# A change to a kernel

A Trainium2 kernel in Tile. Each change is traced through the code before it is run; then its result is given, and at the end why.

## The inputs

From the reference program:

~~~python
kernel_name = 'mk_flamingo_gated_d4_seqx_r4_de1ee5'
~~~

The reference program's inputs, by name, type and shape:

~~~text
x: float32 [8, 256, 256]
ctx_1024: float32 [8, 256, 256]
mask_Bx1xSxS2_ik1: int32 [8, 1, 256, 256]
g_xattn: float32 [4]
g_ffn: float32 [4]
L0_ffn_routing_token: float32 [256]
L0_ffn_light_gamma: float32 [256]
L0_ffn_light_w1: float32 [256, 128]
L0_ffn_light_b1: float32 [128]
L0_ffn_light_w2: float32 [128, 256]
L0_ffn_light_b2: float32 [256]
L0_ffn_heavy_gamma: float32 [256]
L0_ffn_heavy_w1: float32 [256, 1024]
L0_ffn_heavy_b1: float32 [1024]
L0_ffn_heavy_w2: float32 [1024, 256]
L0_ffn_heavy_b2: float32 [256]
L1_xattn_Wq: float32 [256, 256]
L1_xattn_bq: float32 [256]
L1_xattn_Wk: float32 [256, 256]
L1_xattn_bk: float32 [256]
L1_xattn_Wv: float32 [256, 256]
L1_xattn_bv: float32 [256]
L1_xattn_Wo: float32 [256, 256]
L1_xattn_bo: float32 [256]
L1_ffn_Wr: float32 [256, 8]
L1_ffn_W1: float32 [8, 256, 1024]
L1_ffn_b1: float32 [8, 1024]
L1_ffn_W2: float32 [8, 1024, 256]
L1_ffn_b2: float32 [8, 256]
L2_xattn_W_q: float32 [256, 256]
L2_xattn_W_k: float32 [256, 256]
L2_xattn_W_v: float32 [256, 256]
L2_xattn_W_o: float32 [256, 256]
L2_xattn_b_o: float32 [256]
L2_ffn_norm_weight: float32 [256]
L2_ffn_gate_w: float32 [8, 256]
L2_ffn_w1: float32 [8, 512, 256]
L2_ffn_b1: float32 [8, 512]
L2_ffn_w2: float32 [8, 256, 512]
L2_ffn_b2: float32 [8, 256]
L3_xattn_Wq: float32 [256, 256]
L3_xattn_bq: float32 [256]
L3_xattn_Wkv: float32 [256, 512]
L3_xattn_bkv: float32 [512]
L3_xattn_Wo: float32 [256, 256]
L3_xattn_bo: float32 [256]
L3_ffn_w1: float32 [1024, 256]
L3_ffn_conv_w: float32 [1024, 1, 3]
L3_ffn_conv_b: float32 [1024]
L3_ffn_w2: float32 [256, 1024]
~~~

## The kernel

This version passes the check below. Parts that the changes do not touch are left out, as marked.

~~~python
from contextlib import ExitStack
from functools import partial
import concourse.bass as bass
import concourse.tile as tile
from concourse import mybir
from concourse.masks import make_identity
from concourse._compat import with_exitstack
F32 = mybir.dt.float32
BF16 = mybir.dt.bfloat16
F16 = mybir.dt.float16
I32 = mybir.dt.int32
AF = mybir.ActivationFunctionType
ALU = mybir.AluOpType
AX = mybir.AxisListType
P = 128
B, S, D = 8, 256, 256
NH, DK = 16, 16
T = B * S
NT = T // P
DC = D // P
BLK = 512
TPB = 4
NE = 8
NTL = 2 * T // P + NE - 1
USED = 36
TPE = T // P
NEG = -(2.0**100)
EARLY = 2
LAG, FIRST = 17, 14
AHEAD, VLAG = 3, 1
QP = (0, 1, 0, 1, 2, 0, 1)
KP = (0, 1, 1, 0, 0, 2, 2)
RND = 12582912.0
@with_exitstack
def kernel_body(ctx: ExitStack, tc: tile.TileContext, a: dict, out: bass.AP):
    nc = tc.nc
    const = ctx.enter_context(tc.tile_pool(name="const", bufs=1))
    xpool = ctx.enter_context(tc.tile_pool(name="xpool", bufs=1))
    awpool = ctx.enter_context(tc.tile_pool(name="awpool", bufs=1))
    keep = ctx.enter_context(tc.tile_pool(name="keep", bufs=1))
    work = ctx.enter_context(tc.tile_pool(name="work", bufs=2))
    small = ctx.enter_context(tc.tile_pool(name="small", bufs=4))
    ps_s = ctx.enter_context(tc.tile_pool(name="ps_s", bufs=3, space=bass.MemoryType.PSUM))
    ps_t = ctx.enter_context(tc.tile_pool(name="ps_t", bufs=2, space=bass.MemoryType.PSUM))
    ps_o = ctx.enter_context(tc.tile_pool(name="ps_o", bufs=1, space=bass.MemoryType.PSUM))
    ps_m = ctx.enter_context(tc.tile_pool(name="ps_m", bufs=2, space=bass.MemoryType.PSUM))
    dram = ctx.enter_context(tc.tile_pool(name="dram", bufs=1, space=bass.MemoryType.DRAM))
    def bank(pool, tag, name):
        return pool.tile([P, 512], F32, tag=tag, name=name)
    x = []
    for b in range(B):
        for i in range(2):
            t = 2 * b + i
            xt = xpool.tile([P, D], F32, tag=f"x{t}", name=f"x{t}")
            x.append(xt)
    ident = const.tile([P, P], F32, tag="ident", name="ident")
    make_identity(nc, ident)
    ones = const.tile([P, P], F32, tag="ones", name="ones")
    nc.vector.memset(ones, 1.0)
    identb = const.tile([P, P], BF16, tag="identb", name="identb")
    nc.vector.tensor_copy(identb, ident)
    onesb = const.tile([P, P], BF16, tag="onesb", name="onesb")
    nc.vector.memset(onesb, 1.0)
    nhalf = const.tile([P, 2, TPB], F32, tag="nhalf", name="nhalf")
    nc.gpsimd.memset(nhalf, -0.5)
    HC = P // DK
    em8i = const.tile([P, NE], I32, tag="em8i", name="em8i")
    nc.gpsimd.iota(em8i, [[1, NE]], base=-NE, channel_multiplier=0)
    em8 = const.tile([P, NE], F32, tag="em8", name="em8")
    nc.vector.tensor_copy(em8, em8i)
    ioti = const.tile([P, P], I32, tag="ioti", name="ioti")
    nc.gpsimd.iota(ioti, [[1, P]], base=0, channel_multiplier=0)
    iot = const.tile([P, P], F32, tag="iot", name="iot")
    nc.vector.tensor_copy(iot, ioti)
    prowi = const.tile([P, 1], I32, tag="prowi", name="prowi")
    nc.gpsimd.iota(prowi, [[0, 1]], base=0, channel_multiplier=1)
    prow = const.tile([P, 1], F32, tag="prow", name="prow")
    nc.vector.tensor_copy(prow, prowi)
    before = const.tile([P, P], F32, tag="before", name="before")
    nc.vector.tensor_scalar(before, iot, prow, None, ALU.is_gt)
    tokidi = const.tile([P, NT], I32, tag="tokidi", name="tokidi")
    nc.gpsimd.iota(tokidi, [[P, NT]], base=0, channel_multiplier=1)
    tokid = const.tile([P, NT], F32, tag="tokid", name="tokid")
    nc.vector.tensor_copy(tokid, tokidi)
    erow = const.tile([P, NE], F32, tag="erow", name="erow")
    qrow = const.tile([P, 1], F32, tag="qrow", name="qrow")
# ... lines 87 to 90 left out
    graw = const.tile([P, 8], F32, tag="graw", name="graw")
    nc.scalar.dma_start(graw[:, 0:4], a["g_xattn"].partition_broadcast(P))
    nc.scalar.dma_start(graw[:, 4:8], a["g_ffn"].partition_broadcast(P))
    tg = const.tile([P, 8], F32, tag="tg", name="tg")
    nc.scalar.activation(tg, graw, AF.Tanh)
    def load(name, shape, src):
        t = const.tile(shape, F32, tag=name, name=name)
        nc.scalar.dma_start(t, src)
        return t
    def row(name):
        t = small.tile([1, D], F32, tag="row", name=f"row_{name}", bufs=1)
        nc.scalar.dma_start(t, a[name].rearrange("(o n) -> o n", o=1))
        return t
    def pin(ins):
        return tc.keep_in_program_order(ins)
    def stats(tiles, name, again=None, hold=False):
        n = len(tiles)
        st = small.tile([P, TPB, 6], F32, tag="lnst", name=f"lnst_{name}")
        mv = small.tile([P, TPB, 2], F32, tag="lnmv", name=f"lnmv_{name}")
        for i, t in enumerate(tiles):
            nc.vector.bn_stats(st[:, i, :], x[t])
            nc.vector.bn_aggr(mv[:, i, :], st[:, i, :])
        k = 1 if again is None else 2
        ve = small.tile([P, 2, TPB], F32, tag="rsv", name=f"rsv_{name}")[:, :k, :n]
        nc.vector.tensor_scalar(ve[:, 0, :], mv[:, :n, 1], 1e-5, None, ALU.add)
        if again is not None:
            nc.vector.reciprocal(ve[:, 1, :], ve[:, 0, :])
            nc.vector.tensor_tensor(ve[:, 1, :], ve[:, 1, :], mv[:, :n, 1], ALU.mult)
            nc.vector.tensor_scalar(ve[:, 1, :], ve[:, 1, :], again[0], None, again[1])
        rs = small.tile([P, 2, TPB], F32, tag="rsr", name=f"rsr_{name}")[:, :k, :n]
# ... lines 121 to 124 left out
    def apply(dst, t, st, i):
        nc.vector.tensor_scalar(
            dst, x[t], st[0][:, i, 0:1], st[1][:, i : i + 1], ALU.subtract, ALU.mult
        )
    NS = len(QP)
    NR = NS * DK
    ctxT = []
    def mm(out, lhsT, rhs, start, stop):
        pin(nc.tensor.matmul(
            out, lhsT=lhsT, rhs=rhs, start=start, stop=stop, skip_group_check=True
        ))
    def turn(out, in_, idn):
        pin(nc.tensor.transpose(out, in_, idn))
    def split(dst, src, tmp, engine):
        engine.tensor_copy(dst[0], src)
        engine.tensor_tensor(tmp, src, dst[0], ALU.subtract)
        engine.tensor_copy(dst[1], tmp)
        engine.tensor_tensor(dst[2], tmp, dst[1], ALU.subtract)
    kkeep = [
        keep.tile([P, HC, DC, S], BF16, tag=f"ks{k}", name=f"kstack_{k}") for k in range(EARLY)
    ]
    vkeep = [
        keep.tile([P, 2, NH, 2 * DK], F32, tag=f"va{k}", name=f"va_{k}") for k in range(EARLY)
    ]
    def ones_of(engine, ks, va):
        nc.sync.dma_start(
            ks[NR : NR + 3].rearrange("r h c s -> r (h c s)"), onesb[: 3 * HC * DC * S // P]
        )
        engine.memset(va[:, :, :, DK : DK + 1], 1.0)
        engine.memset(va[:, :, :, DK + 1 :], 0.0)
    def attention(layers):
# ... lines 156 to 158 left out
        def setup(l):
            y = lay[l] = {"bq": None, "bk": None}
            for n in "qkvo":
                w = awpool.tile([P, DC, D], F32, tag=f"w{n}", name=f"w{n}{l}")
# ... lines 163 to 172 left out
        def bias(l):
            y = lay[l]
            bo, bv = y["bo"], y["bv"]
            pb = bank(ps_m, "m", f"pgb{l}")[:, :D]
            if bv is not None:
                for c in range(DC):
                    bvb = keep.tile([P, P], F32, tag="bvb", name=f"bvb{l}_{c}", bufs=2)
                    nc.vector.tensor_copy(bvb, bv[:, c : c + 1].to_broadcast([P, P]))
                    mm(pb, bvb, y["o"][:, c, :], c == 0, False)
            mm(pb, ones[0:1, :], bo, bv is None, True)
            y["gb"] = keep.tile([P, D], F32, tag="gb", name=f"gb{l}")
            nc.vector.tensor_scalar(y["gb"], pb, tg[:, l : l + 1], None, ALU.mult)
        def first(p, s, j, c=None, scale=1.0, bias=None):
            n = f"{s}{layers[0]}_{j}"
            if not c:
                ops[j, s] = (
                    keep.tile([P, 3, DC * S], BF16, tag="pc", name=f"pc_{n}", bufs=2),
                    keep.tile([P, DC * S], F32, tag="res", name=f"res_{n}", bufs=2),
# ... lines 191 to 194 left out
            if c is None:
                p = p.rearrange("p c s -> p (c s)")
            if bias is not None:
                nc.scalar.activation(pc, p, AF.Identity, bias=bias)
                nc.vector.scalar_tensor_tensor(r, p, bias, pc, ALU.add, ALU.subtract)
# ... lines 200 to 205 left out
        def stack(s, j, c=None, quick=False):
            n = f"{s}{layers[0]}_{j}"
            pc, r = ops[j, s]
            st = stacks[s][j % 3]
            if c is not None:
                cols = slice(c * S, (c + 1) * S)
                pc, r, st = pc[:, :, cols], r[:, cols], st[:, :, c, :]
# ... lines 213 to 217 left out
            dr = dram.tile([3, P, w], BF16, tag=f"{s}dr{w}", name=f"dr_{n}_{c}", bufs=2)
            engines = [nc.sync] if c is None else [nc.sync, nc.scalar]
            hold = pin if layers[0] == 0 and j == 0 else lambda d: d
            hold(engines[0].dma_start(dr.rearrange("i p n -> p i n"), pc))
            rows = dr.rearrange("i (d h) n -> (i d) h n", h=HC)
            part, k = QP if s == "q" else KP, 0
            while k < NS:
                e = k + 1
                while e < NS and part[e] == part[e - 1] + 1:
                    e += 1
                hold(engines[k % len(engines)].dma_start(
                    st[k * DK : e * DK], rows[part[k] * DK : (part[e - 1] + 1) * DK]
                ))
                k = e
            return stacks[s][j % 3]
        lead = layers[0] > 0
        def prep(j, l, b):
            n = f"{l}_{b}"
            o = ops[j] = {"l": l, "b": b}
            def begin():
                if l == 0 and j < EARLY:
                    ones_of(nc.vector, stacks["k"][j], vas[j])
                o["nm"] = pool.tile([P, 2, NH], F32, tag="nm", name=f"nm_{n}", bufs=3)
            def ones_own():
                ones_of(nc.gpsimd, stacks["k"][j], vas[j])
            def context():
                hold = pin if j < 2 else lambda d: d
                cx = pool.tile([P, 2, D], F32, tag="cx", name=f"cx_{n}", bufs=1)
                hold(nc.sync.dma_start(cx, a["ctx_1024"][b].rearrange("(i p) d -> p i d", p=P)))
                for i in range(2):
                    hold(nc.sync.dma_start(x[2 * b + i], a["x"][b, i * P : (i + 1) * P, :]))
                mk = pool.tile([P, 2, S], I32, tag="mk", name=f"mk_{n}", bufs=1)
# ... lines 250 to 252 left out
                o["bias"] = pool.tile([P, 2, S], BF16, tag="mb", name=f"mb_{n}", bufs=3)
                nc.vector.tensor_scalar(o["bias"], mk, 0.0, NEG, ALU.is_equal, ALU.mult)
                o["cx"] = cx
            def contextT():
                cT = xpool.tile([P, DC, S], F32, tag=f"ctxT{b}", name=f"ctxT{b}")
                pt = bank(ps_m, "m", f"pc_{n}").rearrange("p (c s) -> p c s", c=DC)
                for i in range(2):
                    for c in range(DC):
# ... lines 261 to 268 left out
            def contextV():
                for i in range(2):
                    for c in range(DC):
                        nc.gpsimd.tensor_copy(
                            vas[j % 3][:, i, c * HC : (c + 1) * HC, 0:DK],
                            o["cx"][:, i, c * P : (c + 1) * P].rearrange("p (d h) -> p h d", h=HC),
                        )
            def biasT():
                pb = bank(ps_m, "m", f"pmb_{n}").bitcast(BF16)[:, : 2 * S]
                pb = pb.rearrange("p (j q) -> p j q", j=2)
                for i in range(2):
                    for j in range(2):
                        turn(
                            pb[:, j, i * P : (i + 1) * P],
                            o["bias"][:, i, j * P : (j + 1) * P], identb,
                        )
                o["biasT"] = pool.tile([P, 2, S], BF16, tag="mbT", name=f"mbT_{n}", bufs=3)
                nc.scalar.copy(o["biasT"], pb)
            def measure():
                o["st"] = stats([2 * b, 2 * b + 1], f"a{n}", hold=lead and j < 2)
            def norm():
                xn = o["xn"] = work.tile([P, 2, D], F32, tag="xn2", name=f"xn_{n}")
# ... lines 291 to 304 left out
            def normT():
                pt = bank(ps_m, "m", f"px_{n}").rearrange("p (c s) -> p c s", c=DC)
                for i in range(2):
                    for c in range(DC):
# ... lines 309 to 312 left out
                if l:
                    xs = o["xs"] = pool.tile([P, DC, S], F32, tag="xs", name=f"xs_{n}", bufs=1)
# ... lines 315 to 318 left out
            def proj(s, oc):
                if oc == 0:
                    o["p"] = bank(ps_m, "m", f"p{s}_{n}").rearrange("p (c s) -> p c s", c=DC)
                src = o["xs"] if s == "q" else ctxT[b]
                for c in range(DC):
# ... lines 324 to 328 left out
                begins = s == "q" and lead and j == 0
                if begins or bias is not None and oc:
                    for k in (oc,) if begins else range(DC):
                        first(
# ... lines 333 to 341 left out
            def vals(i):
                if i == 0:
                    o["p"] = bank(ps_m, "m", f"pv_{n}").rearrange("p (i d) -> p i d", i=2)
                for c in range(DC):
                    mm(
                        o["p"][:, i, :], ctxT[b][:, c, i * P : (i + 1) * P], lay[l]["v"][:, c, :],
                        c == 0, c == DC - 1,
                    )
                nc.scalar.copy(
                    vas[j % 3][:, i, :, 0:DK], o["p"][:, i, :].rearrange("p (h d) -> p h d", d=DK)
                )
# ... lines 353 to 360 left out
            kv = [
                (5, lambda: proj("k", 0)), (6, lambda: proj("k", 1)),
                (7, lambda: vals(0)), (8, lambda: vals(1)),
            ]
            if j < EARLY:
                early.extend(f for _, f in kv)
                kv = []
            if wait is not None:
                kv = [(wait, f) for _, f in kv]
            if not lead:
                k = 0
            return own + [
                (-6, begin), (-5, measure), (-3 + k, norm), (0 + k, normT),
                (2 + k, lambda: proj("q", 0)), (3 + k, lambda: proj("q", 1)),
            ] + kv
        pT, po, oS = {}, {}, {}
        def scores(u):
# ... lines 378 to 387 left out
            if l == 0:
                for i in range(2):
                    masked = pool.tile([P, S], F32, tag="ms", name=f"ms_{u}_{i}", bufs=1)
# ... lines 391 to 398 left out
        def parts(j, c):
            n = f"{layers[0]}_{j}_{c}"
            o = ops[j]
            o["mp", c] = pool.tile([P, 2, 3, HC], BF16, tag="mp", name=f"mp_{n}", bufs=3)
            r = pool.tile([P, 2, HC], F32, tag="mr", name=f"mr_{n}")
            split(
                [o["mp", c][:, :, k] for k in range(3)], o["nm"][:, :, c * HC : (c + 1) * HC], r,
                nc.vector,
            )
        def rows(j, c):
            n = f"{layers[0]}_{j}_{c}"
            o = ops[j]
            pn = bank(ps_m, "m", f"pn_{n}").bitcast(BF16)[: 3 * HC, :S]
            for i in range(2):
                turn(
                    pn[:, i * P : (i + 1) * P],
                    o["mp", c][:, i].rearrange("p k h -> p (k h)"), identb,
                )
            mt = pool.tile([3 * HC, S], BF16, tag="mt", name=f"mt_{n}", bufs=3)
            nc.scalar.copy(mt, pn)
            nc.scalar.dma_start(o["qs"][NR : NR + 3, :, c, :], mt)
        def probs(u):
# ... lines 421 to 432 left out
            pT[u] = pool.tile([P, 2, S], F32, tag="pT", name=f"pT_{layers[0]}_{u}", bufs=6)
            pin(nc.scalar.activation(pT[u], st, AF.Exp))
        def values(j, g):
# ... lines 436 to 445 left out
            if g == 0:
                oS[j] = pool.tile([P, 4, S], F32, tag="oS", name=f"oS_{n}", bufs=1)
            if g % 2:
                nc.scalar.copy(oS[j][:, g - 1 : g + 1, :], po.pop(j))
        def finish(j, l, b):
            gate = tg[:, l : l + 1]
            def sums(i):
                n = f"{l}_{b}_{i}"
                acc = bank(ps_m, "m", f"acc_{n}")
                for g in range(4):
                    turn(acc[:, g * P : (g + 1) * P], oS[j][:, g, i * P : (i + 1) * P], ident)
                acc = acc.rearrange("p (h d) -> p h d", d=2 * DK)
                rd = small.tile([P, NH, 1], F32, tag="rd", name=f"rd_{n}")
                nc.vector.reciprocal(rd, acc[:, :, DK : DK + 1])
                o = pool.tile([P, D], F32, tag="o", name=f"o_{n}")
# ... lines 461 to 468 left out
            def back(i):
                n = f"{l}_{b}_{i}"
                o = ops[j]["o", i]
                pm = bank(ps_m, "m", f"pm_{n}")
                for c in range(DC):
                    turn(pm[:, c * P : (c + 1) * P], o[:, c * P : (c + 1) * P], ident)
                oT = pool.tile([P, D], F32, tag="oT", name=f"oT_{n}")
                nc.scalar.copy(oT, pm[:, :D])
                ops[j]["oT", i] = oT
            def out(i):
                xt, oT = x[2 * b + i], ops[j]["oT", i]
                py = bank(ps_m, "m", f"py_{l}_{b}_{i}")[:, :D]
                for c in range(DC):
                    mm(py, oT[:, c * P : (c + 1) * P], lay[l]["o"][:, c, :], c == 0, c == DC - 1)
                nc.vector.scalar_tensor_tensor(xt, py, gate, xt, ALU.mult, ALU.add)
            steps = (sums, back, out) if l else (sums,)
            return [
                (5 + 2 * k + i, lambda f=f, i=i: f(i))
                for k, f in enumerate(steps) for i in range(2)
            ]
        jobs = [(l, b) for l in layers for b in range(B)]
        NU = len(jobs) * NH
        todo, early = {}, []
        slot = []
# ... lines 493 to 495 left out
        def plan(at, f, *args):
            todo.setdefault(at, []).append(lambda: f(*args))
        for j, (l, b) in enumerate(jobs):
            if l and b == 0:
                if j:
                    plan(NH * (j - 2) - AHEAD - 6, setup, l)
                    plan(NH * (j - 2) - AHEAD - 6, bias, l)
                else:
                    early += [lambda l=l: setup(l), lambda l=l: bias(l)]
            for at, f in prep(j, l, b):
                plan(NH * (j - 2) - AHEAD + at, f)
            for c in range(DC):
                at = slot[NH * j + HC * c + HC - 1] + 1
                plan(at, parts, j, c)
                plan(at + (3 - (c == 0) if j == 0 else 4), rows, j, c)
            for at, f in finish(j, l, b):
                plan(NH * (j + 1) + at, f)
        def own(s, k):
            return pool.tile([P, HC, DC, S], BF16, tag=f"{s}s{k}", name=f"{s}stack{layers[0]}_{k}", bufs=1)
        stacks["k"] = list(kkeep)
        vas += vkeep
        hold = set()
        def run(pool_, extra=(), ahead=()):
            nonlocal pool
            pool = pool_
            for at, f in ahead:
                plan(at, f, pool)
                if isinstance(f, partial):
                    hold.add(at)
            stacks["k"] += [own("k", k) for k in range(EARLY, 3)]
            stacks["q"] = [own("q", k) for k in range(3)]
            vas.extend(
                pool.tile(
                    [P, 2, NH, 2 * DK], F32, tag=f"va{k}", name=f"va{layers[0]}_{k}", bufs=1
                )
                for k in range(EARLY, 3)
            )
            for at, f in extra:
                plan(at, f)
            ahead_of = {}
            for i, u in enumerate(slot):
                ahead_of.setdefault(u, []).append(i)
            for u in range(min(todo), max(max(todo), NU + VLAG + 4) + 1):
                for i in ahead_of.get(u, ()):
                    scores(i)
                if 0 <= u < NU:
                    probs(u)
                v = u - VLAG - 4
                if 0 <= v < NU and v % 4 == 0:
                    values(v // NH, v % NH // 4)
                for f in todo.pop(u, ()):
                    f()
        return early, run
    def normal(name):
        return work.tile([P, 2, D], F32, tag="xn", name=f"fxn_{name}")
    def turn_pair(src, name):
        pv = bank(ps_m, "m", f"pt_{name}").rearrange("p (c s) -> p c s", c=DC)
        for i in range(2):
            for c in range(DC):
                turn(pv[:, c, i * P : (i + 1) * P], src[:, i, c * P : (c + 1) * P], ident)
        return pv
    def ffn0(pool):
        NL, NHV = 128, 1024
        nh = (NL + NHV) // P
        w = {}
        def load_weights():
            w1 = pool.tile([P, DC, NL + NHV], F32, tag="f0w1", name="f0w1", bufs=1)
            w2 = pool.tile([P, nh, D], F32, tag="f0w2", name="f0w2", bufs=1)
            pin(nc.sync.dma_start(
                w1[:, :, :NL], a["L0_ffn_light_w1"].rearrange("(c p) h -> p c h", p=P)
            ))
            pin(nc.sync.dma_start(
                w1[:, :, NL:], a["L0_ffn_heavy_w1"].rearrange("(c p) h -> p c h", p=P)
            ))
            pin(nc.sync.dma_start(
                w2[:, 0:1, :], a["L0_ffn_light_w2"].rearrange("(c p) o -> p c o", p=P)
            ))
            pin(nc.sync.dma_start(
                w2[:, 1:, :], a["L0_ffn_heavy_w2"].rearrange("(c p) o -> p c o", p=P)
            ))
            gl = load("gl", [P, DC], a["L0_ffn_light_gamma"])
            gh = load("gh", [P, DC], a["L0_ffn_heavy_gamma"])
            b1 = const.tile([P, nh], F32, tag="f0b1", name="f0b1")
            nc.scalar.dma_start(b1[:, 0:1], a["L0_ffn_light_b1"])
            nc.scalar.dma_start(b1[:, 1:], a["L0_ffn_heavy_b1"])
            b2 = pool.tile([P, 2, D], F32, tag="f0b2", name="f0b2", bufs=1)
            for k, n in enumerate(("light", "heavy")):
                nc.scalar.dma_start(b2[:, k, :], a[f"L0_ffn_{n}_b2"].partition_broadcast(P))
            nc.vector.tensor_tensor(b2[:, 0, :], b2[:, 0, :], b2[:, 1, :], ALU.add)
            nc.vector.tensor_scalar(b2[:, 0, :], b2[:, 0, :], tg[:, 4:5], None, ALU.mult)
            w.update(w1=w1, w2=w2, b1=b1, b2=b2[:, 0, :], g=(gl, gh))
        def gammas(c):
            for cols, g in zip((slice(0, NL), slice(NL, None)), w["g"]):
                pin(nc.gpsimd.tensor_scalar(
                    w["w1"][:, c, cols], w["w1"][:, c, cols], g[:, c : c + 1], None, ALU.mult
                ))
        def element(b):
            n, o = f"f0_{b}", {}
            tiles = [2 * b, 2 * b + 1]
            def measure():
                o["st"] = stats(tiles, f"f{n}", (1e-24 / D, ALU.max))
            def norm():
                xn = o["xn"] = normal(n)
                mv, rs, rn = o["st"]
                nc.vector.tensor_tensor(rs, rs, rn, ALU.mult)
                for i, t in enumerate(tiles):
                    apply(xn[:, i, :], t, o["st"], i)
                    nc.gpsimd.tensor_tensor(x[t], x[t], w["b2"], ALU.add)
            def normT():
                o["xT"] = pool.tile([P, DC, S], F32, tag="f0xT", name=f"xT_{n}", bufs=1)
                nc.scalar.copy(o["xT"], turn_pair(o["xn"], n))
            def hidden():
                o["h"] = []
                for hc in range(nh):
                    ph = bank(ps_s, "s", f"ph_{n}_{hc}")[:, :S]
                    for c in range(DC):
                        mm(
                            ph, w["w1"][:, c, hc * P : (hc + 1) * P], o["xT"][:, c, :],
                            c == 0, c == DC - 1,
                        )
                    h = pool.tile([P, S], F32, tag="f0h", name=f"h_{n}_{hc}", bufs=nh)
                    pin(
                        nc.scalar.activation(h, ph, AF.Gelu, bias=w["b1"][:, hc : hc + 1])
                    )
                    o["h"].append(h)
            def out(i):
                t = tiles[i]
                py = bank(ps_m, "m", f"y_{n}_{i}")[:, :D]
                for hc, h in enumerate(o["h"]):
                    mm(
                        py, h[:, i * P : (i + 1) * P], w["w2"][:, hc, :], hc == 0, hc == nh - 1
                    )
                nc.vector.scalar_tensor_tensor(x[t], py, tg[:, 4:5], x[t], ALU.mult, ALU.add)
            at = NH * (b + 1)
            return [
                (at + 7, measure), (at + 9, norm), (at + 14, normT), (at + 16, hidden),
                (at + 17, lambda: out(0)), (at + 19, lambda: out(1)),
            ]
        return [(-4, load_weights)] + [(8 + 2 * c, lambda c=c: gammas(c)) for c in range(DC)] + [
            q for b in range(B) for q in element(b)
        ]
    def routing(l, pool, xd, gate, at0):
        w = {}
        kept = lambda n, shape, bufs=1: keep.tile(
            shape, F32, tag=f"rt_{n}", name=f"rt{l}_{n}", bufs=bufs
        )
        w["one"] = kept("one", [P, 2, NT, NE])
        w["q"], w["r"] = kept("q", [P, 2, NT]), kept("r", [P, 2, NT])
        w["c"] = kept("c", [P, 2, NT], 2)
        w["table"] = kept("table", [P, P])
        def load_weights():
            wr = w["wr"] = load(f"wr{l}", [P, DC, NE], a[f"L{l}_ffn_wr"])
            if l == 2:
                nw = w["nw"] = load("nw", [P, DC], a["L2_ffn_norm_weight"])
                for c in range(DC):
                    nc.vector.tensor_scalar(
                        wr[:, c, :], wr[:, c, :], nw[:, c : c + 1], None, ALU.mult
                    )
        logits = {}
        def element(b):
            n, o = f"f{l}_{b}", {}
            tiles = [2 * b, 2 * b + 1]
            def measure():
                o["st"] = stats(tiles, f"f{n}", None if l == 1 else (1e-6, ALU.add))
            def norm(i):
                if i == 0:
                    o["xn"] = normal(n)
                xn, t = o["xn"][:, i, :], tiles[i]
                apply(xn, t, o["st"], i)
                if l == 2:
                    nc.vector.scalar_tensor_tensor(x[t], xn, tg[:, 6:7], x[t], ALU.mult, ALU.add)
                    nc.vector.tensor_scalar(xn, xn, o["st"][2][:, i : i + 1], None, ALU.mult)
                if i:
                    nc.sync.dma_start(
                        xd.rearrange("(t p) d -> p t d", p=P)[:, 2 * b : 2 * b + 2, :], o["xn"]
                    )
            def normT():
                o["xT"] = pool.tile([P, DC, S], F32, tag="fxT", name=f"xT_{n}", bufs=1)
                nc.scalar.copy(o["xT"], turn_pair(o["xn"], n))
            def out():
                pl = bank(ps_m, "m", f"pl{n}")[:, : 2 * NE].rearrange("p (t e) -> p t e", e=NE)
                for i in range(2):
                    for c in range(DC):
                        mm(
                            pl[:, i, :], o["xT"][:, c, i * P : (i + 1) * P], w["wr"][:, c, :],
                            c == 0, c == DC - 1,
                        )
                logits[b] = pool.tile([P, 2, NE], F32, tag="rt_lg", name=f"rt{n}_lg", bufs=2)
                nc.vector.tensor_copy(logits[b], pl)
            at = at0 + NH * (b + 1)
            return [
                (at + 11, measure), (at + 13, lambda: norm(0)), (at + 14, lambda: norm(1)),
                (at + 17, normT), (at + 19, out),
            ]
        def block(blk, b0, nb):
            n, o = f"f{l}_{blk}", {}
            nt = 2 * nb
            shape = [P, nt, NE]
            em = em8[:, None, :].to_broadcast(shape)
            here = slice(2 * b0, 2 * b0 + nt)
            def tmp(tag, s=shape, dt=F32):
                return pool.tile(s, dt, tag=f"rt_{tag}", name=f"rt{n}_{tag}", bufs=1)
            def join():
                if nb == 1:
                    o["lg"] = logits.pop(b0)
                    return
                lg = o["lg"] = tmp("lgs")
                for i in range(nb):
                    nc.vector.tensor_copy(lg[:, 2 * i : 2 * i + 2, :], logits.pop(b0 + i))
            def best(src, k):
                m = tmp(f"m{k}", [P, nt, 1])
                nc.vector.tensor_reduce(m, src, AX.X, ALU.max)
                eq = tmp("eq")
                nc.vector.tensor_tensor(eq, src, m.to_broadcast(shape), ALU.is_equal)
                nc.vector.tensor_tensor(eq, eq, em, ALU.mult)
                first = tmp("first", [P, nt, 1])
                nc.vector.tensor_reduce(first, eq, AX.X, ALU.min)
                one = w["one"][:, k, here, :]
                nc.vector.tensor_tensor(one, em, first.to_broadcast(shape), ALU.is_equal)
                return m, one
            def choose1():
                join()
                o["m1"], o["one1"] = best(o["lg"], 0)
            def choose2():
                rest = tmp("rest")
                nc.vector.scalar_tensor_tensor(
                    rest, o["one1"], -3.0e38, o["lg"], ALU.mult, ALU.add
                )
                o["m2"], o["one2"] = best(rest, 1)
            def count():
                both = o["both"] = tmp("both")
                nc.vector.tensor_tensor(both, o["one1"], o["one2"], ALU.add)
                run = o["run"] = keep.tile(
                    [P, nt + 1, NE], F32, tag="rt_run", name=f"rt{n}_run", bufs=2
                )
                if blk:
                    nc.vector.tensor_copy(run[:, 0, :], w["total"])
                else:
                    nc.vector.memset(run[:, 0, :], 0.0)
                for t in range(nt):
                    nc.vector.tensor_tensor(
                        run[:, t + 1, :], run[:, t, :], both[:, t, :], ALU.add
                    )
                w["total"] = run[:, nt, :]
            def weigh():
                e = tmp("e", [P, nt, 1])
                nc.vector.tensor_tensor(e, o["m2"], o["m1"], ALU.subtract)
                nc.scalar.activation(e, e, AF.Exp)
                e = e[:, :, 0]
                wa, wb = w["c"][:, 0, here], w["c"][:, 1, here]
                nc.vector.tensor_scalar(wa, e, 1.0, None, ALU.add)
                nc.vector.reciprocal(wa, wa)
                nc.vector.tensor_scalar(wa, wa, gate, None, ALU.mult)
                nc.vector.tensor_tensor(wb, wa, e, ALU.mult)
            def rank():
                pr = bank(ps_m, "m", f"rank{n}")[:, : nt * NE]
                o["rank"] = pr.rearrange("p (t e) -> p t e", e=NE)
                mm(pr, before, o["both"].rearrange("p t e -> p (t e)"), True, False)
# ... lines 754 to 783 left out
            def tabulate(h):
                pt = bank(ps_m, "m", f"tab{n}_{h}")[:, :P]
                for k in range(2):
                    for i in range(2):
                        mm(
                            pt, o["at", h, k][:, i].rearrange("p e q -> p (e q)"),
                            o["id", h, k][:, i, :], k + i == 0, k + i == 2,
                        )
                if blk + h:
                    nc.vector.tensor_tensor(w["table"], w["table"], pt, ALU.add)
                else:
                    nc.vector.tensor_copy(w["table"], pt)
# ... lines 796 to 799 left out
            for h in range(nb):
                plan += [
                    (28 + 3 * h, lambda h=h: place(h, 0)), (29 + 3 * h, lambda h=h: place(h, 1)),
                    (32 + 3 * h, lambda h=h: tabulate(h)),
                ]
            return [(at + k, f) for k, f in plan]
        blocks = [(b, 2) for b in range(0, B - 2, 2)] + [(B - 2, 1), (B - 1, 1)]
        return w, [(at0, load_weights)] + [q for b in range(B) for q in element(b)] + [
            q for k, (b, nb) in enumerate(blocks) for q in block(k, b, nb)
        ]
    def slots(l, pool, scratch, w, nsets):
        def tmp(tag, s, dt=F32):
            return scratch.tile(s, dt, tag=f"sl_{tag}", name=f"sl{l}_{tag}", bufs=1)
        ptot = bank(ps_m, "m", f"tot{l}")[:, :NE]
        mm(ptot, ones, w["total"], True, True)
        nt_ = tmp("nt", [P, NE])
# ... lines 816 to 833 left out
        nc.vector.tensor_scalar(col, iot[:, :NTL], tl, None, ALU.is_equal)
        ptok = bank(ps_m, "m", f"tok{l}")[:, :NTL]
        mm(ptok, w["table"], col, True, True)
        per = -(-NTL // nsets)
# ... lines 838 to 850 left out
        same = tmp("same", [P, nsets, per - 1])
        nc.vector.tensor_tensor(same, ts[:, :, 1:], ts[:, :, : per - 1], ALU.is_equal)
        wrow = pool.tile([P, n], I32, tag="wrow", name=f"wrow{l}", bufs=1)
        wv = wrow.rearrange("p (w i) -> p w i", w=nsets)
# ... lines 855 to 858 left out
        toki = pool.tile([P, NTL], I32, tag="toki", name=f"toki{l}", bufs=1)
        nc.vector.tensor_copy(toki, ptok)
        def tokens():
            si = keep.tile([P, 2, NT], I32, tag="rt_si", name=f"rt{l}_si", bufs=2)
# ... lines 863 to 873 left out
        used = pool.tile([P, 1], I32, tag="used", name=f"used{l}", bufs=1)
        nc.vector.tensor_copy(used, run[:, NE - 1 : NE])
        return toki, wrow, tokens(), used
    def gather(dst, src, rows, **kw):
        return nc.gpsimd.indirect_dma_start(
            out=dst, out_offset=None, in_=src,
            in_offset=bass.IndirectOffsetOnAxis(ap=rows, axis=0), **kw,
        )
    def experts(l, pool, xd, weight, rows, nh, scale, early, nsets, apart):
        toki, wrow, si, used = rows
        yd = dram.tile([NTL * P, D], F32, name=f"yd{l}")
        per = -(-NTL // nsets)
        n1, n2 = DC * nh * P + nh, nh * D + D
        wsets = [
            pool.tile([P, n1 + n2], F32, tag=f"we{k}", name=f"we{l}_{k}", bufs=1)
# ... lines 889 to 896 left out
        def tokens(k, end):
            if k < end:
                j = order[k]
                xg[j] = pool.tile([P, D], F32, tag="xg", name=f"xg{l}_{j}", bufs=5)
                pin(gather(xg[j], xd[:, :], toki[:, j : j + 1]))
        def weights(k, part):
            if k < NTL and part < len(cuts):
                j = order[k]
                lo, hi = cuts[part]
                pin(gather(
                    wsets[j // per][:, lo:hi], a[f"L{l}_ffn_w{'ab'[part] if apart else ''}"],
                    wrow[:, j : j + 1], bounds_check=NE * P - 1, oob_is_err=False,
                ))
        def turns(k):
            if k >= NTL:
                return
            j = order[k]
            pv = bank(ps_m, "m", f"ptg{l}_{j}")[:, : DC * P].rearrange("p (c s) -> p c s", c=DC)
            x_ = xg.pop(j)
            for c in range(DC):
                turn(pv[:, c, :], x_[:, c * P : (c + 1) * P], ident)
            xT = turned[j] = pool.tile([P, DC, P], F32, tag="xgT", name=f"xgT{l}_{j}", bufs=2)
# ... lines 919 to 924 left out
        def first(k):
            j = order[k]
            xT = turned.pop(j)
            h = hs[j] = pool.tile([P, nh, P], F32, tag="hg", name=f"hg{l}_{j}", bufs=2)
            w = wsets[j // per]
            for g in range(nh // 4):
                ph = bank(ps_s, "s", f"phg{l}_{j}_{g}").rearrange("p (k s) -> p k s", k=4)
                for k in range(4):
                    hc = 4 * g + k
                    for c in range(DC):
                        lo = c * nh * P + hc * P
                        mm(ph[:, k, :], w[:, lo : lo + P], xT[:, c, :], c == 0, c == DC - 1)
                for k in range(4):
                    hc = 4 * g + k
                    nc.scalar.activation(
                        h[:, hc, :], ph[:, k, :], AF.Gelu,
                        bias=w[:, n1 - nh + hc : n1 - nh + hc + 1],
                    )
        def second(k):
            j = order[k]
            py = bank(ps_t, "t", f"yg{l}_{j}")[:, :D]
            h = hs.pop(j)
            w = wsets[j // per][:, n1:]
            for hc in range(nh):
                mm(py, h[:, hc, :], w[:, hc * D : (hc + 1) * D], hc == 0, hc == nh - 1)
            ys = pool.tile([P, D], F32, tag="ysb", name=f"ysb{l}_{j}", bufs=3)
            nc.vector.tensor_tensor(ys, py, w[:, nh * D :], ALU.add)
            nc.sync.dma_start(yd[j * P : (j + 1) * P, :], ys)
        AHEADX = 4
# ... lines 954 to 961 left out
        turns(0)
        early = sorted(early, key=lambda q: q[0])
        def after(k, hi):
            return next((i for i in range(k + 1, hi) if order[i] // per == order[k] // per), NTL)
# ... lines 966 to 986 left out
        with tc.If(n > USED):
            for part in range(len(cuts)):
                weights(USED, part)
            for k in range(USED, min(USED + AHEADX, NTL)):
                tokens(k, NTL)
            turns(USED)
            run_tiles(USED, NTL)
        def element(b):
            rows = [(t, k) for t in (2 * b, 2 * b + 1) for k in range(2)]
            g = []
            def fetched(pool, k):
                t, c = rows[k]
                g.append(pool.tile([P, D], F32, tag="yg", name=f"yg{l}_{b}_{k}", bufs=4))
                pin(gather(g[k], yd[:, :], si[:, c, t : t + 1]))
            def added(pool, i):
                for k, (t, c) in list(enumerate(rows))[2 * i : 2 * i + 2]:
                    pin(nc.vector.scalar_tensor_tensor(
                        x[t], g[k], weight[:, c, t : t + 1], x[t], ALU.mult, ALU.add
                    ))
            at = NH * (b - 2) - AHEAD
            return [(at - 16 + k, lambda p, k=k: fetched(p, k)) for k in range(4)] + [
                (at - 9 + 2 * i, partial(added, i=i)) for i in range(2)
            ]
        return [q for b in range(B) for q in element(b)]
    def ffn3(home):
        nh = 8
        TAPS = (0,), (0,)
        w = {}
        def hbuf(name):
            return home.tile([P, nh, S], F32, tag="f3h", name=name, bufs=2)
        def load_weights():
            cw = w["cw"] = load("cw", [P, nh, 3], a["L3_ffn_conv_w"])
            w["cb"] = load("cb", [P, nh], a["L3_ffn_conv_b"])
            w["nrnd"] = const.tile([P, 1], F32, tag="nrnd", name="nrnd")
            nc.vector.memset(w["nrnd"], -RND)
            w["hp"] = [home.tile([P, 2, S + 2], F32, tag=f"f3hp{k}", name=f"hp_{k}") for k in range(2)]
# ... lines 1023 to 1025 left out
            for g in TAPS[-1]:
                d = w["tap", g] = home.tile([P, 2, 3, P], F32, tag=f"f3tap{g}", name=f"tap_{g}")
# ... lines 1028 to 1032 left out
        def ternary(n, at):
            o = {}
            q = home.tile([P, DC * nh * P], BF16, tag=f"f3q{n}", name=f"f3q{n}")
            if n == 1:
                w["q1"] = q.rearrange("p (c o) -> p c o", c=DC)
            else:
                w["q2"] = q.rearrange("p (h o) -> p h o", h=nh)
            def fetch():
                o["w"] = hbuf(f"f3raw{n}").rearrange("p k o -> p (k o)")
                nc.sync.dma_start(
                    o["w"].rearrange("p (c o) -> p c o", o=a[f"L3_ffn_w{n}"].shape[1]),
                    a[f"L3_ffn_w{n}"].rearrange("(c p) o -> p c o", p=P),
                )
            def total():
                o["ab"] = small.tile([P, 1], F32, tag="wab1", name=f"wab1{n}")
                nc.vector.tensor_reduce(
                    o["ab"], o["w"], AX.X, ALU.add, apply_absolute_value=True
                )
            def mean():
                pm = bank(ps_m, "m", f"wsum{n}")[:, 0:1]
                mm(pm, ones, o["ab"], True, True)
                m = w[f"m{n}"] = const.tile([P, 1], F32, tag=f"wm{n}", name=f"wm{n}")
                nc.vector.tensor_scalar(m, pm, 1.0 / (D * nh * P), 1e-5, ALU.mult, ALU.max)
                o["rm"] = small.tile([P, 1], F32, tag="wrm", name=f"wrm{n}")
                nc.vector.reciprocal(o["rm"], m)
                if n == 2:
                    w["m2g"] = const.tile([P, 1], F32, tag="m2g", name="m2g")
                    nc.vector.tensor_scalar(
                        w["m2g"], m, tg[:, 7:8], 1.0 / 127.0, ALU.mult, ALU.mult
                    )
            def quarter(k):
                t = o["w"][:, k * BLK : (k + 1) * BLK]
                nc.vector.tensor_scalar(t, t, o["rm"], 1.0, ALU.mult, ALU.min)
                nc.vector.tensor_scalar(t, t, -1.0, RND, ALU.max, ALU.add)
                nc.vector.tensor_scalar(
                    q[:, k * BLK : (k + 1) * BLK], t, RND, None, ALU.subtract
                )
            return [(at // 3, fetch), (at, total), (at + 1, mean)] + [
                (at + 2 + k, lambda k=k: quarter(k)) for k in range(4)
            ]
        def across(cols, name):
            pb = bank(ps_m, "m", f"bc_{name}")[:, :S]
            for i in range(2):
                mm(
                    pb[:, i * P : (i + 1) * P], cols[:, i : i + 1].to_broadcast([P, P]), ident,
                    True, True,
                )
            return pb
        def element(pool, b):
            n, o = f"f3_{b}", {}
            tiles = [2 * b, 2 * b + 1]
            def measure():
                o["st"] = stats(tiles, f"f{n}")
            def norm():
                xn = o["xn"] = normal(n)
                for i, t in enumerate(tiles):
                    apply(xn[:, i, :], t, o["st"], i)
                am = o["am"] = small.tile([P, 2], F32, tag="am", name=f"am_{n}")
                nc.vector.tensor_reduce(am, xn, AX.X, ALU.max, apply_absolute_value=True)
            def round_():
                xn, am = o["xn"], o["am"]
                nc.vector.tensor_scalar(am, am, 1e-5, None, ALU.max)
                qs = small.tile([P, 2], F32, tag="qs", name=f"qs_{n}")
                nc.vector.reciprocal(qs, am)
                nc.vector.tensor_scalar(qs, qs, 127.0, None, ALU.mult)
                nc.vector.tensor_scalar(am, am, w["m1"], 1.0 / 127.0, ALU.mult, ALU.mult)
                for i in range(2):
                    nc.vector.tensor_scalar(
                        xn[:, i, :], xn[:, i, :], qs[:, i : i + 1], RND, ALU.mult, ALU.add
                    )
                o["y"] = hbuf(f"h_{n}")
            def whole(dst, src):
                nc.scalar.activation(dst, src, AF.Identity, bias=w["nrnd"])
            def normT():
                o["xqT"] = pool.tile([P, DC, S], BF16, tag="f3xT", name=f"xqT_{n}")
                whole(o["xqT"], turn_pair(o["xn"], n))
                o["dq"] = pool.tile([P, 1, S], F32, tag="f3dq", name=f"dq_{n}")
                nc.scalar.copy(o["dq"][:, 0, :], across(o["am"], f"dq_{n}"))
            def hidden(g):
                ph = bank(ps_m, "m", f"ph_{n}_{g}").rearrange("p (k s) -> p k s", k=2)
                for k in range(2):
                    hc = 2 * g + k
                    for c in range(DC):
                        mm(
                            ph[:, k, :], w["q1"][:, c, hc * P : (hc + 1) * P], o["xqT"][:, c, :],
                            c == 0, c == DC - 1,
                        )
# ... lines 1120 to 1126 left out
                for k in range(2):
                    hc = 2 * g + k
                    y = o["y"][:, hc, :]
                    nc.scalar.activation(
                        y, hp[:, k, 0:S], AF.Identity,
                        bias=w["cb"][:, hc : hc + 1], scale=cw[:, hc, 0:1],
                    )
                    for t in (1, 2):
                        nc.vector.scalar_tensor_tensor(
                            y, hp[:, k, t : t + S], cw[:, hc, t : t + 1], y, ALU.mult, ALU.add
                        )
            def convolve(g):
                hp = w["hp"][g % 2]
                pc = bank(ps_m, "m", f"cv_{n}_{g}").rearrange("p (k s) -> p k s", k=2)
                for k in range(2):
                    for t in range(3):
# ... lines 1143 to 1146 left out
                for k in range(2):
                    hc = 2 * g + k
                    nc.scalar.activation(
                        o["y"][:, hc, :], pc[:, k, :], AF.Identity, bias=w["cb"][:, hc : hc + 1]
                    )
            def silu():
                o["yt"] = pool.tile([P, 2, nh * P], F32, tag="f3yt", name=f"yt_{n}", bufs=1)
                for i in range(2):
                    for h in range(2):
                        py = bank(ps_m, "m", f"yt_{n}_{i}_{h}")
                        for k in range(4):
                            turn(
                                py[:, k * P : (k + 1) * P],
                                o["y"][:, 4 * h + k, i * P : (i + 1) * P], ident,
                            )
                        pin(nc.scalar.activation(
                            o["yt"][:, i, h * BLK : (h + 1) * BLK], py, AF.Silu
                        ))
            def largest():
                ym = o["ym"] = small.tile([P, 2], F32, tag="ym", name=f"ym_{n}")
                for i in range(2):
                    nc.vector.tensor_reduce(
                        ym[:, i : i + 1], o["yt"][:, i, :], AX.X, ALU.max,
                        apply_absolute_value=True,
                    )
                nc.vector.tensor_scalar(ym, ym, 1e-5, None, ALU.max)
                ysc = o["ysc"] = small.tile([P, 2], F32, tag="ysc", name=f"ysc_{n}")
                nc.vector.reciprocal(ysc, ym)
                nc.vector.tensor_scalar(ysc, ysc, 127.0, None, ALU.mult)
                nc.vector.tensor_scalar(ym, ym, w["m2g"], None, ALU.mult)
            def quantize(i):
                y = o["yt"][:, i, :]
                nc.vector.tensor_scalar(y, y, o["ysc"][:, i : i + 1], RND, ALU.mult, ALU.add)
            def back(i, h):
                if i + h == 0:
                    o["q"] = pool.tile([P, nh, S], BF16, tag="f3qy", name=f"qy_{n}", bufs=1)
                pq = bank(ps_m, "m", f"qt_{n}_{i}_{h}")
                for k in range(4):
                    hc = 4 * h + k
                    turn(pq[:, k * P : (k + 1) * P], o["yt"][:, i, hc * P : (hc + 1) * P], ident)
                whole(
                    o["q"][:, 4 * h : 4 * h + 4, i * P : (i + 1) * P],
                    pq.rearrange("p (k s) -> p k s", k=4),
                )
            def out_(i):
                t = tiles[i]
                py = bank(ps_m, "m", f"y_{n}_{i}")[:, :D]
                for hc in range(nh):
                    mm(
                        py, o["q"][:, hc, i * P : (i + 1) * P], w["q2"][:, hc, :],
                        hc == 0, hc == nh - 1,
                    )
                nc.vector.scalar_tensor_tensor(
                    x[t], py, o["ym"][:, i : i + 1], x[t], ALU.mult, ALU.add
                )
                nc.sync.dma_start(out[t // 2, t % 2 * P : (t % 2 + 1) * P, :], x[t])
            at = NH * (b + 1)
            plan = [
                (11, measure), (13, norm), (14, round_), (15, normT), (31, silu), (33, largest),
                (35, lambda: quantize(0)), (36, lambda: quantize(1)),
            ]
            for g in range(nh // 2):
                plan.append((17 + 2 * g, lambda g=g: hidden(g)))
                if g in TAPS[b == B - 1]:
                    plan.append((18 + 2 * g, lambda g=g: convolve(g)))
            plan += [(37 + k, lambda k=k: back(*divmod(k, 2))) for k in range(4)]
            plan += [(42 + i, lambda i=i: out_(i)) for i in range(2)]
            return [(at + k, f) for k, f in plan]
        def pieces(pool):
            return [q for b in range(B) for q in element(pool, b)]
        return [(0, load_weights)] + ternary(1, 8) + ternary(2, 16), pieces
    def moe(l, nh, nsets, apart, w, xd, early, between=(), scale=None):
        with tc.tile_pool(name=f"c{l}", bufs=1) as pool:
            with tc.tile_pool(name=f"rt{l}", bufs=1) as tmp:
                rows = slots(l, pool, tmp, w, nsets)
                early[1]()
            with tc.tile_pool(name=f"f{l}", bufs=1) as tiles:
                return experts(l, tiles, xd, w["c"], rows, nh, scale, between, nsets, apart)
    xd = [dram.tile([T, D], F32, name=f"xd{l}") for l in (1, 2)]
    def tail(early, end):
        at = [11, 12, 13, 14, 15, 23, 24, 25, 26]
        return [(end + k, f) for k, f in zip(at, early[:1] + early[2:])]
    early, run = attention((0, 1))
    early, run2 = attention((2,))
    with tc.tile_pool(name="r1", bufs=2) as pool:
# ... lines 1232 to 1235 left out
    with tc.tile_pool(name="r2", bufs=2) as pool:
        w, pieces = routing(2, pool, xd[1], tg[:, 6:7], 0)
        run2(pool, pieces + tail(early, NH * B), ahead)
    with tc.tile_pool(name="f3w", bufs=1) as home:
        weights, pieces = ffn3(home)
        ahead = moe(2, 4, 5, False, w, xd[1], early, weights, w["nw"])
        with tc.tile_pool(name="r3", bufs=2) as pool:
            run3(pool, pieces(pool), ahead)
def _layout(inputs):
    import numpy as np
    g = {k: np.asarray(v) for k, v in inputs.items()}
    def cols(v):
        v = v.reshape(*v.shape[:-1], v.shape[-1] // P, P)
        return np.moveaxis(v, -1, 0)
    def chunks(w):
        return w.reshape(DC, P, -1).transpose(1, 0, 2)
# ... lines 1252 to 1277 left out
    r["L2_ffn_wr"] = chunks(g["L2_ffn_gate_w"].T)
    for l, w1, w2 in (
        (1, g["L1_ffn_W1"], g["L1_ffn_W2"]),
        (2, g["L2_ffn_w1"].transpose(0, 2, 1), g["L2_ffn_w2"].transpose(0, 2, 1)),
    ):
        first = w1.reshape(NE, DC, P, -1).transpose(0, 2, 1, 3).reshape(NE * P, -1)
        b1 = g[f"L{l}_ffn_b1"].reshape(NE, -1, P).transpose(0, 2, 1).reshape(NE * P, -1)
        second = w2.reshape(NE, -1, P, D).transpose(0, 2, 1, 3).reshape(NE * P, -1)
        b2 = np.repeat(g[f"L{l}_ffn_b2"], P, axis=0)
        if l == 1:
# ... lines 1288 to 1295 left out
def _build(shapes):
    import concourse.bacc as bacc
    nc = bacc.Bacc("TRN2", target_bir_lowering=False, num_devices=1)
    a = {
        k: nc.dram_tensor(f"in_{k}", v.shape, mybir.dt.from_np(v.dtype), kind="ExternalInput").ap()
        for k, v in shapes.items()
    }
    out = nc.dram_tensor("out_0", (B, S, D), F32, kind="ExternalOutput").ap()
    with tile.TileContext(nc) as tc:
        kernel_body(tc, a, out)
    return nc
def kernel(**inputs):
    from concourse.bass_utils import run_bass_kernel_spmd
    arrays = _layout(inputs)
    nc = _build(arrays)
    r = run_bass_kernel_spmd(nc, [{f"in_{k}": v for k, v in arrays.items()}], core_ids=[0])
    return r.results[0]["out_0"]
~~~

## The check

Each version is built for the chip and then run in the instruction-level simulator with its race detector on. The run must end, and the outputs must be finite and agree with the reference within bounds. A version can fail by a data race, a semaphore race, a deadlock, NaN or inf, wrong values, a read of memory that it has not written, or a refusal by the build. The simulator fills memory that was never written with NaN and refuses most reads of bytes that still belong to an earlier tile. Tile gives a tile its slot at its first write; tiles of one tag take their slots in the order in which the code first writes them, while other ready work may be reordered; a deadlock over slots is found when the kernel is built. The race detector takes semaphore waits and drains, with what follows from them, as order. Queue order serves between TensorE's matmuls and transposes, except in the row-tile case below; on another engine it does not order a compute instruction's write after an earlier compute instruction's read, whatever the distance. It also counts as data races, when nothing orders them, two engines on one PSUM bank and 32-partition quadrant, reads included; two matmuls from different row tiles of one tiling mode into one bank and quadrant; and two Pool instructions in which different Q7 cores both read or both write the same 16 partitions, the cores being counted from each operand's start partition. A wait on an engine's compute instruction covers its earlier compute instructions. Most reads of SBUF or PSUM bytes last written under another tensor's name are refused, padding included.

## Change 1, to the kernel above

~~~diff
--- before.py
+++ after.py
@@ -618,18 +618,24 @@
                         nc.scalar.activation(h, ph, AF.Gelu, bias=w["b1"][:, hc : hc + 1])
                     )
                     o["h"].append(h)
-            def out(i):
+            def out(i, part):
                 t = tiles[i]
-                py = bank(ps_m, "m", f"y_{n}_{i}")[:, :D]
-                for hc, h in enumerate(o["h"]):
+                if part == 0:
+                    o["py"] = bank(ps_m, "m", f"y_{n}_{i}")[:, :D]
+                py = o["py"]
+                for hc in range(nh * part // 3, nh * (part + 1) // 3):
                     mm(
-                        py, h[:, i * P : (i + 1) * P], w["w2"][:, hc, :], hc == 0, hc == nh - 1
-                    )
+                        py, o["h"][hc][:, i * P : (i + 1) * P], w["w2"][:, hc, :],
+                        hc == 0, hc == nh - 1,
+                    )
+                if part < 2:
+                    return
                 nc.vector.scalar_tensor_tensor(x[t], py, tg[:, 4:5], x[t], ALU.mult, ALU.add)
             at = NH * (b + 1)
             return [
                 (at + 7, measure), (at + 9, norm), (at + 14, normT), (at + 16, hidden),
-                (at + 17, lambda: out(0)), (at + 19, lambda: out(1)),
+            ] + [
+                (at + 17 + k, lambda k=k: out(k // 3, k % 3)) for k in range(6)
             ]
         return [(-4, load_weights)] + [(8 + 2 * c, lambda c=c: gammas(c)) for c in range(DC)] + [
             q for b in range(B) for q in element(b)
~~~

### Trace

1. The diff, in `ffn0.element`.
- Hunk 1a: `out(i)` becomes `out(i, part)`. The PSUM tile `y_{n}_{i}` (pool `ps_m`, tag "m", bufs=2, `[P, 512]` F32, one bank, columns `:D`) is taken only at `part == 0` and kept in `o["py"]`. The `hc` loop covers a third of `nh`. The final `scalar_tensor_tensor` on `x[t]` runs only at part 2.
- Hunk 1b: the plan entries at `at + 17` and `at + 19` become six entries, `at + 17 + k`, calling `out(k // 3, k % 3)`.

2. Indices. `nh = (128 + 1024) // 128 = 9`. Part 0 runs hc 0 to 2, part 1 runs 3 to 5, part 2 runs 6 to 8. All nine chunks are covered once. `start` is `hc == 0` (part 0), `stop` is `hc == 8` (part 2). k = 0, 1, 2 give i = 0 and k = 3, 4, 5 give i = 1. `k=k` binds each lambda. `o["py"]` is replaced at k = 3, after k = 2 has read it. Operands, dtypes and engines are those of the old lines: fp32 SBUF `h` and `w2` into PSUM, and one PSUM input on VectorE.

3. Timeline, with `at = 16(b + 1)`. The group for i = 0 is open from at+17 to at+19, and for i = 1 from at+20 to at+22. For b = 0 these are steps 33 to 35 and 36 to 38; for b = 3, 81 to 83 and 84 to 86; for b = 7, 145 to 147 and 148 to 150. With 16 jobs NU = 256, so the loop in `run` reaches them all.

4. Can another `start` clear the written-bits of the open group? The Trainium skill, PSUM — Partial Sum Buffer, states that a first matmul clears the bits over its own 2 KiB bank only. `py` is a full `[P, 512]` F32 tile that holds its slot until the VectorE read, so other tiles live in that time sit in other banks. The partial sum survives the gaps.

5. Can the longer hold deadlock the two "m" slots? `mm` and `turn` are pinned to program order. If two other "m" tiles must be live together while `py` is held, the second waits for `py`'s release, which needs later TensorE work queued behind it. One other tile at a time is harmless if its reader does not depend on later steps. Some of the other "m" users fall as follows, with step = 16(b+1) + r:
- `prep` runs at 16(j − 2) − 3 + offset. With k = 0 (`if not lead: k = 0`): `normT` at −3 ≡ 13, `proj("q", 0)` at 15, `proj("q", 1)` at 16, `proj("k", 0)` at r = 18, `proj("k", 1)` at 19, `vals(0)` at 20, `vals(1)` at 21.
- `finish` for l = 0: `sums` at offsets 5 and 6, which is r = 21 and 22 for job b + 1.
- `rows` depends on `slot`.
The lines that build `slot`, the `own` list, `wait`, and which of `proj` and `vals` a layer-0 job runs are left out (353 to 360, 493 to 495).

6. Which layer do those jobs belong to? `proj("k", 0)` of job j lands at 16j − 30 = 16(b+1) + 18, so j = b + 4. For b = 4 to 7 that is j = 8 to 11, layer 1, where `lay[l]["v"]` exists. `sums` of job b + 1 is layer 0 for b ≤ 6; for b = 7, job 8 has `sums` at 21 and 22, `back` at 23 and 24.

7. Order inside a step: `plan` appends, and the `extra` entries are planned in `run` after the job loop, so `out` parts come last in their step. Run b = 4 (at = 80, j = 8):
- 97: `py0` takes slot A.
- 98: `proj("k", 0)` takes `pk` in slot B; `py0` part 1.
- 99: `proj("k", 1)` writes `pk`; for "k" `begins` is false, and the printed call of `first` sits under `oc`, so `pk` is read here; `py0` part 2, A freed.
- 100: `vals(0)` takes `pv`; then `py1` part 0 takes the other slot. Both slots are held: `pv` until `vals(1)`, `py1` until step 102.
- 101: job order puts `sums(0)` of job 5 (16·6 + 5 = 101) before `vals(1)` of job 8 (16·6 − 3 + 8 = 101), since the loop plans j = 5 first. `sums` calls `bank(ps_m, "m", "acc_…")` and writes it with pinned `turn`.

8. Does `acc` get a slot at step 101? `pv` was allocated under `if i == 0` in `vals` and is written again in `vals(1)`: `mm(o["p"][:, i, :], …)`, pinned and later in program order than the `turn` calls of `sums(0)`. `py1` still needs hc 3 to 8, also pinned and later. So the first `turn` into `acc` needs a slot, the slot needs `pv` or `py1` released, and both releases need TensorE instructions kept behind that `turn`. That is a cycle. In the passing code `out(1)` opened and closed at at+19 = 99, so at step 101 only `pv` and `acc` were live, two tiles in two slots. The count of the old code agrees with `bufs=2`; the new one needs three.

9. Can the unseen lines remove it? `if wait is not None: kv = [(wait, f) …]` moves all four kv steps to one offset for some jobs. The cycle needs only one of j = 8 to 11 to keep the printed offsets 7 and 8. For j = 9, b = 5: `vals(0)` at 116, `py1` at 116, `sums(0)` of job 6 at 117, `vals(1)` at 117: the same pattern. For j = 11, b = 7: 148, 148, then `sums(0)` of job 8 at 16·9 + 5 = 149 ahead of `vals(1)`. The `j < EARLY` branch affects j = 0 and 1 only. Lines 1232 to 1235, which pass the `ffn0` pieces to `run`, are left out; planned in any position within step 100, `py1` still spans step 101.

10. Remaining places. `o["h"]` (tag "f0h", bufs = 9) is last read at at+22; the next `hidden` writes at at+32, so the slots are free. `x[2b+1]` is now finished at at+22 instead of at+19. Its next reader is `measure` of job 8 + b at 16(6 + b) − 8, far later, and a `routing` measure comes later again. No SBUF or PSUM space is added.

11. Weighing. The arithmetic, the flags and the data order hold. The one fault is the slot cycle on tag "m" among `pv`, `py1` and `acc`, which follows from pinned program order and not from timing, so it is met on every schedule and found when the kernel is built. The residual doubt is the unseen `wait` value. The forecast is a deadlock.

Verdict before the run: it deadlocks (chance of passing: 7 in 100).

### Result

The version deadlocked.

~~~text
DeadlockException: Deadlock detected!
Tile wq2_6838 (needed by I-6839, InstDMACopy from kernel.py::163) is waiting for a slot of tag 'wq' of pool 'awpool' (bufs=1); all of that tag's slots are held by wq1_2835.
Tile wk2_6840 (needed by I-6841, InstDMACopy from kernel.py::163) is waiting for a slot of tag 'wk' of pool 'awpool' (bufs=1); all of that tag's slots are held by wk1_2837.
Tile wv2_6842 (needed by I-6843, InstDMACopy from kernel.py::163) is waiting for a slot of tag 'wv' of pool 'awpool' (bufs=1); all of that tag's slots are held by wv1_2839.
Tile wo2_6844 (needed by I-6845, InstDMACopy from kernel.py::163) is waiting for a slot of tag 'wo' of pool 'awpool' (bufs=1); all of that tag's slots are held by wo1_2841.
Tile row_L3_bo_12362 (needed by I-12363, InstDMACopy from kernel.py::102) is waiting for a slot of tag 'row' of pool 'small' (bufs=1); all of that tag's slots are held by row_L2_bo_6847.
Tile pn_0_6_1_3180 (needed by I-3181, InstMatmult from kernel.py::137) is waiting for a slot of tag 'm' of pool 'ps_m' (bufs=2); all of that tag's slots are held by pk_1_0_3161, y_f0_4_0_3144.
If the tiles on a line above must be live at the same time, raise bufs= for their tag or give some of them another tag.
  line 1316, in kernel: nc = _build(arrays)
  line 1310, in _build: with tile.TileContext(nc) as tc:
~~~

## Trying a fix

The message stops on `pn_0_6_1` of tag "m", whose two slots `pk_1_0` and `y_f0_4_0` hold. Step 8 of the trace found this kind of cycle at step 101; the run meets it earlier, likely at 99. `y_f0_4_0` opens at 97 and closes only in part 2, at 99. `pk_1_0` opens at 98 and needs `proj("k", 1)` at 99. `rows(6, 1)` was planned with job 6, ahead of both, and its pinned `turn` blocks them. Holding `o["py"]` in tag "m" over three steps set it off. The `w…` and `row` lines name later loads, likely behind this stop. The partial sum needs a bank outside "m". All eight banks are taken, so it must share; `ps_s` has three slots, more than any other pool. Both halves use this one allocation.

~~~diff
--- before.py
+++ after.py
@@ -622,5 +622,5 @@
                 t = tiles[i]
                 if part == 0:
-                    o["py"] = bank(ps_m, "m", f"y_{n}_{i}")[:, :D]
+                    o["py"] = bank(ps_s, "s", f"y_{n}_{i}")[:, :D]
                 py = o["py"]
                 for hc in range(nh * part // 3, nh * (part + 1) // 3):
~~~

The projection no longer holds an "m" slot, which also clears the cycle of step 101. The bank total stays at eight. While one "s" slot is held, two serve attention; `hidden` of the next element comes ten steps after the last part. The risk is the left-out use of "s": it must release each tile without TensorE work from a later step. The printed pieces suggest that each call reads its own tile, so a pass is likely. Chance of passing: 88 in 100.

The patched version passed the check.

The run confirms that no slot cycle is left and that the check passes; the patched version was not run on a chip. The patch cures the fault and keeps all six parts. It gives up one of three "s" slots while each group is open. "more than any other pool" is true only of the PSUM pools: `small` has `bufs=4`. That attention releases its "s" tiles in time was a guess at left-out lines, as was step 99.

## Why change 1 failed

Both releases in tag "m" need matmuls kept behind the blocked `turn`. That rule comes from the code: `mm` and `turn` pass through `pin`, which is `tc.keep_in_program_order`, so no schedule can bring the releases forward. In the original, `out(0)` opened and closed inside step 97, so its tile was never held while a later step opened another. A tile held across steps is safe only where the other tiles of its tag still find a slot that is free or that is released without work pinned behind their first write.

On a chip. The build stops while the instructions are being ordered, so no program exists and nothing reaches a chip.

The trace in hindsight. The outcome was reached by the right rule (step 5) but through a later cycle. Step 7's "99: ... `py0` part 2, A freed" is false: the build stalls before that. Step 11's "The one fault is the slot cycle ... among `pv`, `py1` and `acc`" is false: the cycle through `rows` comes first. Step 5 named `rows` but gave it no step, because `slot` is unprinted, and step 7 then omitted it; step 9 left the unseen `wait` as a doubt. The id 3161 of `pk_1_0`, between 3144 and 3180, fits the printed offset 5 for job 8. The step-101 cycle was not run by itself; the patched version lacks it, as `py1` takes no slot of tag "m".

To carry over. When a change spreads one accumulation group over several plan steps while TensorE work is pinned to program order, list every tile of that PSUM tag that is still held when the span opens or is first written inside it, including those planned from computed offsets such as `rows`. Check that each of them, at its first write, finds a slot that is free or that is released without work pinned behind that write, starting from the first span.
